# Extra row- and column-tiled identity matmuls, fp16 and fp32, at the end of the second layer's TensorE stream

A Trainium2 kernel in raw Bass, reviewed for correctness before it was run.

## The reference

~~~python
import numpy as np
import jax
import jax.numpy as jnp
def _softmax(x, axis=-1):
    return jax.nn.softmax(x, axis=axis)
def _gelu(x):
    return jax.nn.gelu(x, approximate=True)
def _silu(x):
    return jax.nn.silu(x)
def _sigmoid(x):
    return jax.nn.sigmoid(x)
def _layernorm(x, axis=-1, eps=1e-05):
    m = jnp.mean(x, axis=axis, keepdims=True)
    v = jnp.var(x, axis=axis, keepdims=True)
    return (x - m) / jnp.sqrt(v + eps)
def _scatter_add(tgt, idx, src, axis=0):
    return tgt.at[idx].add(src)
def _segment_sum(src, seg, n):
    return jax.ops.segment_sum(src, seg, n)
kernel_name = 'mk_xattn_ffn_d2_seqx_r4_af35d9'
def setup_inputs(seed: int=0):
    np.random.seed(seed)
    _w = jnp.asarray
    def _rec_inputs():
        import jax
        import jax.numpy as jnp
        _rk = jax.random.key(seed)
        x = 7.22e-05 + 1 * jax.random.normal(jax.random.fold_in(_rk, 1), (1, 2048, 256), jnp.float32)
        _lenS = 2048 - jax.random.randint(jax.random.fold_in(_rk, 7), (1,), 0, max(1, 2048 // 4) + 1, jnp.int32)
        _lenS2 = 1601 - jax.random.randint(jax.random.fold_in(_rk, 8), (1,), 0, max(1, 1601 // 4) + 1, jnp.int32)
        _ctx_1024P = jax.random.normal(jax.random.fold_in(_rk, 11), (1, 16, 256), jnp.float32)
        _ctx_1024c = jax.random.dirichlet(jax.random.fold_in(_rk, 511), 0.3 * jnp.ones((16,), jnp.float32), (1, 1601))
        _ctx_1024t = jnp.einsum('bsk,bkd->bsd', _ctx_1024c, _ctx_1024P)
        _ctx_1024t = _ctx_1024t * jax.lax.rsqrt(jnp.mean(jnp.square(_ctx_1024t)) + 1e-12) * 0.953939
        ctx_1024 = 4.13588e-05 + 0.999923 * (_ctx_1024t + 0.3 * jax.random.normal(jax.random.fold_in(_rk, 611), (1, 1601, 256), jnp.float32))
        _validS = jnp.arange(2048)[None, :] < _lenS[:, None]
        _validS2 = jnp.arange(1601)[None, :] < _lenS2[:, None]
        _causal = jnp.tril(jnp.ones((2048, 2048), dtype=bool))
        mask_Bx1x1xS2_ff1 = jnp.where(jnp.ones((1, 1, 1, 1601), dtype=bool), 1.0, 0.0).astype(jnp.float32)
        mask_BxS2_bf0 = jnp.logical_not(jnp.ones((1, 1601), dtype=bool))
        return (x, ctx_1024, mask_Bx1x1xS2_ff1, mask_BxS2_bf0)
    x, ctx_1024, mask_Bx1x1xS2_ff1, mask_BxS2_bf0 = _rec_inputs()
    def _L0_xattn_setup():
        import jax, jax.numpy as jnp
        import numpy as np
        B, S, D, H = (4, 512, 256, 16)
        HD = D // H
        key = jax.random.key(seed)
        ks = jax.random.split(key, 11)
        scale = 1.0 / np.sqrt(D)
        inp = {'query': jax.random.normal(ks[0], (B, S, D), jnp.float32), 'key': jax.random.normal(ks[1], (B, S, D), jnp.float32), 'value': jax.random.normal(ks[2], (B, S, D), jnp.float32), 'mask': jnp.ones((B, 1, 1, S), jnp.float32), 'wq': jax.random.normal(ks[3], (D, D), jnp.float32) * scale, 'bq': jnp.zeros((D,), jnp.float32), 'wk': jax.random.normal(ks[4], (D, D), jnp.float32) * scale, 'bk': jnp.zeros((D,), jnp.float32), 'wv': jax.random.normal(ks[5], (D, D), jnp.float32) * scale, 'bv': jnp.zeros((D,), jnp.float32), 'wo': jax.random.normal(ks[6], (D, D), jnp.float32) * scale, 'bo': jnp.zeros((D,), jnp.float32)}
        return inp
    _L0_xattn_all = _L0_xattn_setup()
    _L0_xattn_in = {k: v for k, v in _L0_xattn_all.items() if k in ('wq', 'bq', 'wk', 'bk', 'wv', 'bv', 'wo', 'bo')}
    del _L0_xattn_all
    def _L0_ffn_setup():
        import jax, jax.numpy as jnp
        import numpy as np
        B, T, C = (2, 256, 256)
        H = 1024
        E_R, E_S, K = (8, 2, 2)
        def _rmsnorm(x, g):
            eps = jnp.finfo(x.dtype).eps
            return x * jax.lax.rsqrt(jnp.mean(x * x, axis=-1, keepdims=True) + eps) * g
        def _experts_mlp(x, g, W1, b1, W2, b2):
            xn = _rmsnorm(x, g)
            h = jnp.einsum('btc,ech->bteh', xn, W1) + b1
            h = jax.nn.gelu(h, approximate=False)
            return jnp.einsum('bteh,ehc->btec', h, W2) + b2
        key = jax.random.key(seed)
        ks = jax.random.split(key, 12)
        s = 0.02
        return {'u': jax.random.normal(ks[0], (B, T, C), dtype=jnp.float32), 'g_shared': jnp.ones((C,), jnp.float32), 'W1_s': jax.random.normal(ks[1], (E_S, C, H), jnp.float32) * s, 'b1_s': jax.random.normal(ks[2], (E_S, H), jnp.float32) * s, 'W2_s': jax.random.normal(ks[3], (E_S, H, C), jnp.float32) * s, 'b2_s': jax.random.normal(ks[4], (E_S, C), jnp.float32) * s, 'g_routed': jnp.ones((C,), jnp.float32), 'W1_r': jax.random.normal(ks[5], (E_R, C, H), jnp.float32) * s, 'b1_r': jax.random.normal(ks[6], (E_R, H), jnp.float32) * s, 'W2_r': jax.random.normal(ks[7], (E_R, H, C), jnp.float32) * s, 'b2_r': jax.random.normal(ks[8], (E_R, C), jnp.float32) * s, 'centroids': jax.random.normal(ks[9], (C, E_R), jnp.float32) * s}
    _L0_ffn_all = _L0_ffn_setup()
    _L0_ffn_in = {k: v for k, v in _L0_ffn_all.items() if k in ('g_shared', 'W1_s', 'b1_s', 'W2_s', 'b2_s', 'g_routed', 'W1_r', 'b1_r', 'W2_r', 'b2_r', 'centroids')}
    del _L0_ffn_all
    def _L1_xattn_setup():
        import jax, jax.numpy as jnp
        import numpy as np
        DIM = 256
        N_HEAD = 16
        BS, QLEN, KLEN = (4, 512, 512)
        key = jax.random.key(seed)
        ks = jax.random.split(key, 12)
        s = 1.0 / np.sqrt(DIM)
        inp = {'q_in': jax.random.normal(ks[0], (BS, QLEN, DIM), jnp.float32), 'k_in': jax.random.normal(ks[1], (BS, KLEN, DIM), jnp.float32), 'v_in': jax.random.normal(ks[2], (BS, KLEN, DIM), jnp.float32), 'key_padding_mask': jnp.zeros((BS, KLEN), dtype=bool), 'Wq': jax.random.normal(ks[3], (DIM, DIM), jnp.float32) * s, 'bq': jnp.zeros((DIM,), jnp.float32), 'Wk': jax.random.normal(ks[4], (DIM, DIM), jnp.float32) * s, 'bk': jnp.zeros((DIM,), jnp.float32), 'Wv': jax.random.normal(ks[5], (DIM, DIM), jnp.float32) * s, 'bv': jnp.zeros((DIM,), jnp.float32), 'Wo': jax.random.normal(ks[6], (DIM, DIM), jnp.float32) * s, 'bo': jnp.zeros((DIM,), jnp.float32)}
        return inp
    _L1_xattn_all = _L1_xattn_setup()
    _L1_xattn_in = {k: v for k, v in _L1_xattn_all.items() if k in ('Wq', 'bq', 'Wk', 'bk', 'Wv', 'bv', 'Wo', 'bo')}
    del _L1_xattn_all
    def _L1_ffn_setup():
        import jax, jax.numpy as jnp
        import numpy as np
        INPUT_SIZE = 256
        OUTPUT_SIZE = 256
        key = jax.random.key(seed)
        kx, kt, kp, ktn, kpn = jax.random.split(key, 5)
        x = jax.random.normal(kx, (8, 512, INPUT_SIZE), dtype=jnp.float32)
        theta = jax.random.normal(kt, (INPUT_SIZE, OUTPUT_SIZE), dtype=jnp.float32) * 0.02
        phi = jax.random.normal(kp, (INPUT_SIZE, OUTPUT_SIZE), dtype=jnp.float32) * 0.02
        theta_noise = jax.random.normal(ktn, (INPUT_SIZE, OUTPUT_SIZE), dtype=jnp.float32) * 0.01
        phi_noise = jax.random.normal(kpn, (INPUT_SIZE, OUTPUT_SIZE), dtype=jnp.float32) * 0.01
        return {'x': x, 'theta': theta, 'phi': phi, 'theta_noise': theta_noise, 'phi_noise': phi_noise}
    _L1_ffn_all = _L1_ffn_setup()
    _L1_ffn_in = {k: v for k, v in _L1_ffn_all.items() if k in ('theta', 'phi', 'theta_noise', 'phi_noise')}
    del _L1_ffn_all
    return {'x': x, 'ctx_1024': ctx_1024, 'mask_Bx1x1xS2_ff1': mask_Bx1x1xS2_ff1, 'mask_BxS2_bf0': mask_BxS2_bf0, 'L0_xattn_wq': _L0_xattn_in['wq'], 'L0_xattn_bq': _L0_xattn_in['bq'], 'L0_xattn_wk': _L0_xattn_in['wk'], 'L0_xattn_bk': _L0_xattn_in['bk'], 'L0_xattn_wv': _L0_xattn_in['wv'], 'L0_xattn_bv': _L0_xattn_in['bv'], 'L0_xattn_wo': _L0_xattn_in['wo'], 'L0_xattn_bo': _L0_xattn_in['bo'], 'L0_ffn_g_shared': _L0_ffn_in['g_shared'], 'L0_ffn_W1_s': _L0_ffn_in['W1_s'], 'L0_ffn_b1_s': _L0_ffn_in['b1_s'], 'L0_ffn_W2_s': _L0_ffn_in['W2_s'], 'L0_ffn_b2_s': _L0_ffn_in['b2_s'], 'L0_ffn_g_routed': _L0_ffn_in['g_routed'], 'L0_ffn_W1_r': _L0_ffn_in['W1_r'], 'L0_ffn_b1_r': _L0_ffn_in['b1_r'], 'L0_ffn_W2_r': _L0_ffn_in['W2_r'], 'L0_ffn_b2_r': _L0_ffn_in['b2_r'], 'L0_ffn_centroids': _L0_ffn_in['centroids'], 'L1_xattn_Wq': _L1_xattn_in['Wq'], 'L1_xattn_bq': _L1_xattn_in['bq'], 'L1_xattn_Wk': _L1_xattn_in['Wk'], 'L1_xattn_bk': _L1_xattn_in['bk'], 'L1_xattn_Wv': _L1_xattn_in['Wv'], 'L1_xattn_bv': _L1_xattn_in['bv'], 'L1_xattn_Wo': _L1_xattn_in['Wo'], 'L1_xattn_bo': _L1_xattn_in['bo'], 'L1_ffn_theta': _L1_ffn_in['theta'], 'L1_ffn_phi': _L1_ffn_in['phi'], 'L1_ffn_theta_noise': _L1_ffn_in['theta_noise'], 'L1_ffn_phi_noise': _L1_ffn_in['phi_noise']}
def reference(x, ctx_1024, mask_Bx1x1xS2_ff1, mask_BxS2_bf0, L0_xattn_wq, L0_xattn_bq, L0_xattn_wk, L0_xattn_bk, L0_xattn_wv, L0_xattn_bv, L0_xattn_wo, L0_xattn_bo, L0_ffn_g_shared, L0_ffn_W1_s, L0_ffn_b1_s, L0_ffn_W2_s, L0_ffn_b2_s, L0_ffn_g_routed, L0_ffn_W1_r, L0_ffn_b1_r, L0_ffn_W2_r, L0_ffn_b2_r, L0_ffn_centroids, L1_xattn_Wq, L1_xattn_bq, L1_xattn_Wk, L1_xattn_bk, L1_xattn_Wv, L1_xattn_bv, L1_xattn_Wo, L1_xattn_bo, L1_ffn_theta, L1_ffn_phi, L1_ffn_theta_noise, L1_ffn_phi_noise):
    import jax
    import jax.numpy as jnp
    def _L0_xattn_ref(query, key, value, mask, wq, bq, wk, bk, wv, bv, wo, bo):
        import jax, jax.numpy as jnp
        import numpy as np
        B, S, D, H = (4, 512, 256, 16)
        HD = D // H
        b = query.shape[0]
        q = query @ wq + bq
        k = key @ wk + bk
        v = value @ wv + bv
        def split_heads(x):
            return x.reshape(b, -1, H, HD).transpose(0, 2, 1, 3)
        q, k, v = (split_heads(q), split_heads(k), split_heads(v))
        score = jnp.einsum('bhqd,bhkd->bhqk', q, k) / jnp.sqrt(jnp.float32(HD))
        score = score + (1.0 - mask) * -1000000000.0
        alpha = jax.nn.softmax(score, axis=-1)
        context = jnp.einsum('bhqk,bhkd->bhqd', alpha, v)
        context = context.transpose(0, 2, 1, 3).reshape(b, -1, D)
        return context @ wo + bo
    def _L0_ffn_ref(u, g_shared, W1_s, b1_s, W2_s, b2_s, g_routed, W1_r, b1_r, W2_r, b2_r, centroids):
        import jax, jax.numpy as jnp
        import numpy as np
        B, T, C = (2, 256, 256)
        H = 1024
        E_R, E_S, K = (8, 2, 2)
        def _rmsnorm(x, g):
            eps = jnp.finfo(x.dtype).eps
            return x * jax.lax.rsqrt(jnp.mean(x * x, axis=-1, keepdims=True) + eps) * g
        def _experts_mlp(x, g, W1, b1, W2, b2):
            xn = _rmsnorm(x, g)
            h = jnp.einsum('btc,ech->bteh', xn, W1) + b1
            h = jax.nn.gelu(h, approximate=False)
            return jnp.einsum('bteh,ehc->btec', h, W2) + b2
        h_s = _experts_mlp(u, g_shared, W1_s, b1_s, W2_s, b2_s).sum(axis=-2)
        scores = jax.nn.sigmoid(u @ centroids)
        gpk, i_topk = jax.lax.top_k(scores, K)
        gk = gpk / scores.sum(axis=-1, keepdims=True)
        routed_all = _experts_mlp(u, g_routed, W1_r, b1_r, W2_r, b2_r)
        routed_topk = jnp.take_along_axis(routed_all, i_topk[..., None], axis=2)
        h_r = (gk[..., None] * routed_topk).sum(axis=-2)
        return u + h_s + h_r
    def _L1_xattn_ref(q_in, k_in, v_in, key_padding_mask, Wq, bq, Wk, bk, Wv, bv, Wo, bo):
        import jax, jax.numpy as jnp
        import numpy as np
        DIM = 256
        N_HEAD = 16
        BS, QLEN, KLEN = (4, 512, 512)
        bs, q_len, _ = q_in.shape
        k_len = k_in.shape[1]
        h = N_HEAD
        d = DIM // h
        q = (q_in @ Wq + bq).reshape(bs, q_len, h, d).transpose(0, 2, 1, 3)
        k = (k_in @ Wk + bk).reshape(bs, k_len, h, d).transpose(0, 2, 1, 3)
        v = (v_in @ Wv + bv).reshape(bs, k_len, h, d).transpose(0, 2, 1, 3)
        score = jnp.einsum('bhqd,bhkd->bhqk', q, k) / jnp.sqrt(jnp.float32(d))
        mask = key_padding_mask[:, None, None, :]
        score = jnp.where(mask, jnp.float32(-1e+30), score)
        attn = jax.nn.softmax(score, axis=-1)
        out = jnp.einsum('bhqk,bhkd->bhqd', attn, v).transpose(0, 2, 1, 3).reshape(bs, q_len, DIM)
        return out @ Wo + bo
    def _L1_ffn_ref(x, theta, phi, theta_noise, phi_noise):
        import jax, jax.numpy as jnp
        import numpy as np
        INPUT_SIZE = 256
        OUTPUT_SIZE = 256
        real = jnp.einsum('bti,io->bto', x, jnp.cos(theta + theta_noise))
        imag = jnp.einsum('bti,io->bto', x, jnp.sin(phi + phi_noise))
        return jnp.sqrt(real * real + imag * imag)
    x = x + _L0_xattn_ref(_layernorm(x, axis=-1), ctx_1024, ctx_1024, mask_Bx1x1xS2_ff1, L0_xattn_wq, L0_xattn_bq, L0_xattn_wk, L0_xattn_bk, L0_xattn_wv, L0_xattn_bv, L0_xattn_wo, L0_xattn_bo)
    x = x + _L0_ffn_ref(_layernorm(x, axis=-1), L0_ffn_g_shared, L0_ffn_W1_s, L0_ffn_b1_s, L0_ffn_W2_s, L0_ffn_b2_s, L0_ffn_g_routed, L0_ffn_W1_r, L0_ffn_b1_r, L0_ffn_W2_r, L0_ffn_b2_r, L0_ffn_centroids)
    x = x + _L1_xattn_ref(_layernorm(x, axis=-1), ctx_1024, ctx_1024, mask_BxS2_bf0, L1_xattn_Wq, L1_xattn_bq, L1_xattn_Wk, L1_xattn_bk, L1_xattn_Wv, L1_xattn_bv, L1_xattn_Wo, L1_xattn_bo)
    x = x + _L1_ffn_ref(_layernorm(x, axis=-1), L1_ffn_theta, L1_ffn_phi, L1_ffn_theta_noise, L1_ffn_phi_noise)
    return x
_drawn_inputs = setup_inputs
def setup_inputs(seed=0):
    import zlib
    import numpy as np
    out = dict(_drawn_inputs(seed))
    spreads = {'L0_xattn_bq': (0.0, 0.448),
     'L0_xattn_bk': (0.0, 2.0),
     'L0_xattn_bv': (0.0, 0.1),
     'L0_xattn_bo': (0.0, 0.1),
     'L0_ffn_g_shared': (1.0, 0.6),
     'L0_ffn_g_routed': (1.0, 0.6),
     'L1_xattn_bq': (0.0, 0.8),
     'L1_xattn_bk': (0.0, 2.0),
     'L1_xattn_bv': (0.0, 0.1),
     'L1_xattn_bo': (0.0, 0.1)}
    factors = {'L0_ffn_b1_s': 8.0,
     'L0_ffn_b2_s': 5.293,
     'L0_ffn_W1_r': 5.93,
     'L0_ffn_b1_r': 8.0,
     'L0_ffn_W2_r': 5.699,
     'L0_ffn_b2_r': 27.263,
     'L0_ffn_centroids': 6.468,
     'L1_ffn_theta': 8.0,
     'L1_ffn_theta_noise': 8.0}
    for name, (base, spread) in spreads.items():
        noise = np.random.default_rng([zlib.crc32(name.encode()), seed]).standard_normal(out[name].shape)
        drawn = base * np.exp(spread * noise) if base else spread * noise
        out[name] = jnp.asarray(drawn.astype(out[name].dtype))
    for name, factor in factors.items():
        out[name] = (out[name] * factor).astype(out[name].dtype)
    return out
~~~

## The kernel before

This version passed the check below.

Parts that the change does not touch are left out, as marked.

~~~python
import concourse.bass as bass
from concourse import mybir
from contextlib import ExitStack
F32 = mybir.dt.float32
BF16 = mybir.dt.bfloat16
F16 = mybir.dt.float16
F32R = mybir.dt.float32r
U8 = mybir.dt.uint8
ALU = mybir.AluOpType
ACT = mybir.ActivationFunctionType
AX = mybir.AxisListType
P = 128
S = 2048
KV = 1601
D = 256
DH = D // P
H = 16
HD = D // H
NT = S // P
KT = (KV + P - 1) // P
KLAST = KV - (KT - 1) * P
CH = 512
NC = S // CH
TPC = CH // P
GROUP = 32
QH = P // GROUP
NQ = H // QH
UNITS = NC * NQ
PARTS = 2
PRODUCTS = ((0, 0), (0, 1), (1, 0))
HALF = P // 2
BLOCK_HEADS = P // HD
E_S, E_R = 2, 8
NE = E_S + E_R
HID = 1024
HT = HID // P
KCH = [(n, min(CH, KV - n)) for n in range(0, KV, CH)]
BCH = [(n, CH) for n in range(0, KV - CH, CH)] + [(KV - 66, 66)]
K_STACK = [0, 0, 1]
Q_STACK = [0, 1, 0]
SHIFT_ROW = HD * len(K_STACK)
MASK_ROW = SHIFT_ROW + PARTS
STACK = MASK_ROW + PARTS
WSCALE = 64.0
SAFE_SCORE = 68.0
LAMBDA = 3.0
PIECE = DH * HID // 2
HPIECE = PIECE // 2
EARLY = 2
PRE_LOADS = 16 * 6
AHEAD = 2
KEYS_AHEAD = 2
HB = 4
V_FIRST = (0, 9)
V_MORE = (0, 11)
V_LATE = 2
CUTS = NE * 4 * 2
CUTS_OF = [0] + [7] * (NQ - 1) + [5] * (UNITS - NQ - 1) + [4]
FIRST_CUT = [sum(CUTS_OF[:u]) for u in range(UNITS + 1)]
assert FIRST_CUT[-1] == CUTS
C_RING = 3
T = 128
COPIED = (1, 2, 3, 5, 6, 7)
MAX_STEPS = 2 * S // T + E_R - 1
SLOTS = (MAX_STEPS + 3) * T
FILLS = 14
WARM = 24
LN_EPS = 1e-5
RMS_EPS = float(2.0 ** -23)
ROUND = 1.5 * 2.0 ** 23
PAIRS = 2 * KT
S_RING = 3
P_RING = 3
Q_RING = 5
GATHERS = 2 * TPC
WAVE_AT = (2, 3, 5, 6, 8, 9)
TWO_PI = 6.283185307179586
# ... lines 78 to 95 left out
def attention(nc, g, layer):
# ... lines 97 to 99 left out
    with ExitStack() as es:
        sb = lambda name, shape, dt: es.enter_context(nc.sbuf_tensor(f"{name}_{layer}", shape, dt))
        sem = lambda name: nc.alloc_semaphore(name=f"{name}_{layer}")
# ... lines 103 to 152 left out
        M_LOADS = len(K_STACK)
        M_QLOADS = len(Q_STACK) + 1
        K_LOADS = QH * len(K_STACK) + 2
        Q_LOADS = 2 * len(Q_STACK) + 2
        Q_FIRST = [QH * len(Q_STACK), *[2 * len(Q_STACK)] * (NQ - 1)]
# ... lines 158 to 238 left out
        NCT = DH * len(KCH) if first else 0
# ... lines 240 to 278 left out
        def load_key_mask(eng, quad):
            for a in range(2):
                eng.dma_start(kst[HALF * a + SHIFT_ROW:HALF * a + STACK, 2 * quad:2 * quad + 2, 0:KV],
                              g.mask_dram.unsqueeze(1).broadcast_to([2 * PARTS, 2, KV])).then_inc(k_loaded[quad], 16)
        def gather(pool, into, c, n, signal):
            t, k = c * TPC + n // 2, n % 2
# ... lines 285 to 287 left out
        def _(sp):
# ... lines 289 to 296 left out
            def load_queries(u):
# ... lines 298 to 300 left out
                for s, part in enumerate(Q_STACK):
                    rows = stack_rows(g.q_dram, part, quad, c * CH, (c + 1) * CH)
                    for a in range(2):
                        sp.dma_start(qst[lanes_of(a, s), b, :, :], rows[a]).then_inc(q_loaded[b], 16)
            def load_shifts(u):
                b, c, quad = u % Q_RING, u // NQ, u % NQ
                rows = g.shift_dram[:, quad * QH:(quad + 1) * QH, c * CH:(c + 1) * CH].rearrange("p (i a) k -> a p i k", a=2)
                for a in range(2):
                    sp.dma_start(qst[HALF * a + SHIFT_ROW:HALF * a + STACK, b, :, :], rows[a]).then_inc(q_loaded[b], 16)
            def load_cut(k):
                e, q, half = piece_of(k)
# ... lines 312 to 341 left out
            def load_later_queries():
                for u in range(1, NQ):
                    for s, part in enumerate(Q_STACK):
                        rows = stack_rows(g.q_dram, part, u, 0, CH)
                        for a in range(2):
                            sp.dma_start(qst[lanes_of(a, s), u, :, :], rows[a]).then_inc(q_loaded[u], 16)
            def load_first_shifts(signal):
                for a in range(2):
                    for u in range(NQ):
                        rows = g.shift_dram[:, u * QH:(u + 1) * QH, 0:CH].rearrange("p (i a) k -> a p i k", a=2)
                        sp.dma_start(qst[HALF * a + SHIFT_ROW:HALF * a + STACK, u, :, :], rows[a]).then_inc(signal, 16)
            def store_query_parts(o):
                sp.wait_ge(q_split, o + 1)
# ... lines 355 to 373 left out
            sp.dma_start(g.mask_dram[0:PARTS, 0:three].rearrange("p (n k) -> p n k", k=CH),
                         ones.unsqueeze(1).broadcast_to([PARTS, KV // CH, CH])).then_inc(mask_stored, 16)
            sp.dma_start(g.mask_dram[0:PARTS, three:KV], ones[:, 0:KV - three]).then_inc(mask_stored, 16)
            if first:
                sp.dma_start(wv, w.wv.rearrange("(c p) n -> p c n", p=P)).then_inc(wv_loaded, 16)
            sp.dma_start(g.shift_dram.rearrange("p h (n s) -> (p h) n s", s=CH),
                         zrow.unsqueeze(1).broadcast_to([2 * PARTS * H, NC, CH])).then_inc(shift_stored, 16)
            if first:
                with nc.allow_non_contiguous_dma("a gain per channel"):
# ... lines 383 to 411 left out
            with safe_is_off(sp):
# ... lines 413 to 422 left out
                sp.wait_ge(v_ready, KT)
                sp.dma_start(slow_kst[SHIFT_ROW:STACK, 0:KV], g.mask_dram).then_inc(m_mask, 16)
                by_head = lambda dram: dram.rearrange("(o r j) k -> o j r k", r=HD, j=BLOCK_HEADS)
                with sp.Fori(0, DH) as o:
                    with sp.Fori(0, BLOCK_HEADS) as j:
                        h = o * BLOCK_HEADS + j
                        for s, p in enumerate(K_STACK):
                            rows = by_head(g.k_dram[p])[bass.ds(o, 1), bass.ds(j, 1)]
                            sp.dma_start(slow_kst[HD * s:HD * (s + 1), 0:KV], rows.rearrange("o j r k -> (o j r) k")).then_inc(m_loaded, 16)
                        with sp.Fori(0, NC) as c:
                            sp.wait_ge(m_topped, h * NT + c * TPC + 2)
                            for s, p in enumerate(Q_STACK):
                                rows = by_head(g.q_dram[p])[bass.ds(o, 1), bass.ds(j, 1), :, bass.ds(c * CH, CH)]
                                sp.dma_start(slow_qst[HD * s:HD * (s + 1), :], rows.rearrange("o j r k -> (o j r) k")).then_inc(m_qloaded, 16)
                            sp.dma_start(slow_qst[SHIFT_ROW:STACK, :],
                                         g.shift_dram[:, bass.ds(h, 1), bass.ds(c * CH, CH)].rearrange("p a s -> p (a s)")).then_inc(m_qloaded, 16)
# ... lines 439 to 503 left out
        def _(pool):
# ... lines 505 to 507 left out
            def load_projection():
                pool.dma_start(bo[:], w.bo.rearrange("(a n) -> a n", a=1).broadcast_to([P, D])).then_inc(bo_loaded, 16)
                for b in range(2):
                    for j in range(QH):
                        pool.dma_start(wo[GROUP * j + HD * b:GROUP * j + HD * (b + 1), :, :],
                                     w.wo.rearrange("(i b j r) n -> b j r i n", i=DH, b=2, j=QH)[b, j]).then_inc(wo_loaded, 16)
                with nc.allow_non_contiguous_dma("a bias per row of values"):
                    for b in range(2):
                        for j in range(QH):
                            pool.dma_start(bvp[GROUP * j + HD * b:GROUP * j + HD * (b + 1), :],
                                           w.bv.rearrange("(i b j r) -> b j r i", i=DH, b=2, j=QH)[b, j]).then_inc(bv_loaded, 16)
            if first:
                nc.gpsimd.memset(g.ident[:], 0.0).then_inc(prepared, 1)
                pool.wait_ge(prepared, 1)
                nc.gpsimd.affine_select(out=g.ident[:], in_=g.ident[:], compare_op=ALU.not_equal, fill=1.0,
# ... lines 523 to 526 left out
                nc.gpsimd.affine_select(out=g.lane[:], in_=g.lane[:], compare_op=ALU.is_ge, fill=0.0, base=0,
                                        pattern=[[-GROUP, QH]], channel_multiplier=1).then_inc(sel_ready, 1)
                pool.wait_ge(sel_ready, 3)
                nc.gpsimd.affine_select(out=g.lane[:], in_=g.lane[:], compare_op=ALU.is_ge, fill=0.0, base=HD - 1,
                                        pattern=[[GROUP, QH]], channel_multiplier=-1).then_inc(sel_ready, 1)
            nc.gpsimd.memset(maskt[:] if first else masku8[:], 1.0 if first else 0).then_inc(maskt_ready, 1)
            if first:
# ... lines 534 to 543 left out
            def add_bias(c):
                pool.wait_ge(xn_ready, TPC * (c + 1))
                nc.gpsimd.tensor_tensor(g.x[:, c * TPC:(c + 1) * TPC, :], g.x[:, c * TPC:(c + 1) * TPC, :],
                                        bo[:].unsqueeze(1).broadcast_to([P, TPC, D]), ALU.add).then_inc(bo_added, 1)
            def scales(c):
                n = 6 * c
# ... lines 550 to 566 left out
            def fill_slots():
# ... lines 568 to 571 left out
                for n in range(FILLS):
                    pool.wait_ge(pv_done, KT + 3 * n)
                    r0, per = n * (SLOTS // FILLS), SLOTS // FILLS // P
                    pool.dma_start(g.slot_dram[r0:r0 + per * P, :].rearrange("(p r) n -> p r n", p=P),
                                   zeros.bitcast(F16)[:, 0:2 * D].unsqueeze(1).broadcast_to([P, per, 2 * D])).then_inc(g.slots_filled, 16)
                sure = 2 * S
                pool.dma_start(g.result_dram[sure:MAX_STEPS * T, :].rearrange("(p r) n -> p r n", p=P),
                               zeros[:, 0:D].unsqueeze(1).broadcast_to([P, (MAX_STEPS * T - sure) // P, D])).then_inc(g.slots_filled, 16)
            def split_rows(c):
                pool.wait_ge(on_ready, TPC * (c + 1))
                if c >= 1:
                    pool.wait_ge(rows_stored, 16 * c)
# ... lines 584 to 749 left out
        def _(dve):
# ... lines 751 to 805 left out
            def largest(o):
                dve.wait_ge(normed, len(BCH) * (o + 1))
                nc.vector.reduce_max(sizes[0:3 * GROUP, o:o + 1], nrm[0:3 * GROUP, 0:CH], AX.X).then_inc(sized, 1)
                nc.vector.reduce_max(sizes[3 * GROUP:P, o:o + 1], nrm[3 * GROUP:P, 0:BCH[-1][1]], AX.X).then_inc(sized, 1)
            nc.vector.memset(zrow, 1.0).then_inc(zero_ready, 1)
            dve.wait_ge(zero_ready, 1)
# ... lines 812 to 817 left out
            if first:
                dve.wait_ge(prepared, 2)
                own = g.ownhead[:].rearrange("p (r j) -> p r j", j=BLOCK_HEADS)
                nc.vector.reduce_sum(own[:, 0, :], g.ident[:].rearrange("p (r j) -> p j r", j=BLOCK_HEADS), AX.X).then_inc(heads_ready, 1)
                dve.wait_ge(heads_ready, 1)
                copies = lambda n: own[:, 0:1, :].broadcast_to([P, n, BLOCK_HEADS])
                nc.vector.tensor_copy(own[:, 1:HD, :], copies(HD - 1)).then_inc(heads_ready, 1)
                nc.vector.tensor_copy(g.headsel[:].rearrange("p (a j) -> p a j", j=BLOCK_HEADS), copies(GROUP // BLOCK_HEADS)).then_inc(heads_ready, 1)
                dve.wait_ge(sel_ready, 4)
                nc.vector.reduce_sum(g.lanes[:, 0:1], g.lane[:], AX.X).then_inc(prepared, 1)
# ... lines 828 to 839 left out
            def bound_matrix():
# ... lines 841 to 843 left out
                nc.vector.tensor_tensor(amat[:], nrm[:, 0:D].rearrange("p (o n) -> p o n", o=DH),
                                        g.ownhead[:].unsqueeze(1).broadcast_to([P, DH, P]), ALU.mult).then_inc(a_ready, 1)
            mask_parts()
            if first:
# ... lines 848 to 874 left out
            with safe_is_off(dve):
                nc.vector.memset(g.marker[:], 0.0).then_inc(m_split, DH)
                for c in range(1, NC):
# ... lines 878 to 887 left out
                    for h in range(DH):
                        n = DH * (c - 1) + h + 1
                        dve.wait_ge(m_turned, n)
                        nc.vector.tensor_copy(xpT[:, 0, h, :], banks[:, h, :]).then_inc(m_high, 1)
                        dve.wait_ge(m_high, n)
                        nc.vector.tensor_tensor(xpT[:, 1, h, :], banks[:, h, :], xpT[:, 0, h, :], ALU.subtract).then_inc(m_copied, 1)
                    dve.wait_ge(q_stored, 16 * DH)
                    if c >= 2:
                        dve.wait_ge(m_qstored, 16 * DH * (c - 1))
                    for o in range(DH):
                        n = DH * (c - 1) + o + 1
                        dve.wait_ge(m_query, n)
                        nc.vector.tensor_scalar(qparts[:, o, 0, :], banks[:, DH + o, :], bqk[:, 0, o:o + 1], None, ALU.add).then_inc(m_step, 1)
                        dve.wait_ge(m_step, n)
                        nc.vector.scalar_tensor_tensor(qparts[:, o, 1, :], banks[:, DH + o, :], bqk[:, 0, o:o + 1],
# ... lines 903 to 923 left out
            def finish(u):
# ... lines 925 to 929 left out
                nc.vector.memset(g.marker[:], 0.0)
                nc.vector.stream_shuffle(spread, osum, [HD * (1 - b)] * GROUP).then_inc(chain_step, 1)
                dve.wait_ge(chain_step, 3 * u + 1)
                nc.vector.reciprocal(spread, spread).then_inc(chain_step, 1)
# ... lines 934 to 937 left out
                if b:
                    if u == 1:
                        dve.wait_ge(bv_loaded, 16 * 2 * QH)
                    nc.vector.scalar_tensor_tensor(packed(c, i), packed(c, i), bvp[:, i:i + 1], osum, ALU.add, ALU.add).then_inc(hpk_done, 1)
                    dve.wait_ge(hpk_done, 2 * c + i + 1)
# ... lines 943 to 994 left out
            def out_normalise(c):
# ... lines 996 to 1003 left out
                for i, t in enumerate(tiles):
                    nc.vector.tensor_scalar(on[:, i, :], g.x[:, t, :], omv[:, i, 0:1], scale[:, i:i + 1],
                                            ALU.subtract, ALU.mult).then_inc(on_ready, 1)
                if first and c < NC - 1:
                    add_norm(c)
            def add_norm(c):
                if first:
                    dve.wait_ge(oscale_step, 2 * c + 2)
                    dve.wait_ge(on_ready, TPC * (c + 1))
                    for i, t in enumerate(range(c * TPC, (c + 1) * TPC)):
                        nc.vector.tensor_scalar(g.x[:, t, :], g.x[:, t, :], ogrow[:, i:i + 1], oshift[:, i:i + 1], ALU.mult, ALU.add)
# ... lines 1015 to 1021 left out
            def take_logits(c):
# ... lines 1023 to 1028 left out
                dve.wait_ge(logit_step, c + 1)
                nc.vector.tensor_tensor(tiles, tiles, orms[:].unsqueeze(2).broadcast_to([P, TPC, E_R]), ALU.mult).then_inc(gate_ready, 1)
            def take_wave(c, i):
                bank = take("wave", c, i)
# ... lines 1033 to 1147 left out
            def finish_halves():
                dve.wait_ge(pv_done, KT * UNITS)
                done = 0
                for i in range(2):
# ... lines 1152 to 1154 left out
                    nc.vector.memset(g.marker[:], 0.0)
                    nc.vector.stream_shuffle(spread[:, cols], osum[:, cols], [0] * GROUP).then_inc(tail_step, 1)
                    dve.wait_ge(tail_step, done + 2)
                    nc.vector.reciprocal(spread[:, cols], spread[:, cols]).then_inc(tail_step, 1)
# ... lines 1159 to 1208 left out
        def _(pe):
# ... lines 1210 to 1253 left out
            def bound_matrix():
                pe.wait_ge(wq_loaded if first else g.pre_loaded, 32 if first else PRE_LOADS)
                pe.wait_ge(brow_ready, 1)
                for o in range(DH):
                    cols = slice(o * P, (o + 1) * P)
                    for c in range(DH):
                        nc.tensor.matmul(nrm[:, cols], wq[:, c, cols], wq[:, c, cols], start=(c == 0), stop=False)
                    last = nc.tensor.matmul(nrm[:, cols], bqrow[:, 1, cols], bqrow[:, 1, cols], start=False, stop=True)
                last.then_inc(a_done, 1)
            def bound(o, n):
                n0, wd = BCH[n]
                bank = claim(("y", o, n))
                nc.tensor.matmul(bank[:, 0:wd], amat[:, o, :], kparts[:, o, 0, n0:n0 + wd],
                                 start=True, stop=True).then_inc(projected, 1)
            def norm(i):
                j = i % len(BCH)
# ... lines 1270 to 1272 left out
                pe.wait_ge(product_ready, i + 1)
                nc.tensor.matmul(nrm[GROUP * j:GROUP * (j + 1), 0:wd], g.headsel[:], product[:, i % 2, 0:wd],
                                 start=True, stop=True, tile_position=(0, GROUP * j)).then_inc(normed, 1)
            if first:
                pe.wait_ge(prepared, 2)
                for n in range(WARM):
                    nc.tensor.transpose(outp[1][:, 0:P], g.ident[:], g.ident[:])
                turn_ctx(0)
                turn_ctx(1)
# ... lines 1282 to 1293 left out
            def project_values(t):
# ... lines 1295 to 1297 left out
                for h in range(DH):
                    last = nc.tensor.matmul(outp[t % 2][0:m, 0:D], g.ctxT[:, h, t * P:t * P + m], wv[:, h, :],
                                            start=(h == 0), stop=(h == DH - 1))
                last.then_inc(v_projected, 1)
# ... lines 1302 to 1327 left out
            with safe_is_off(pe):
                pe.wait_ge(v_ready, KT)
                with pe.Fori(1, NC) as c:
                    pe.wait_ge(m_xn, c * TPC)
                    for h in range(DH):
                        for i in range(TPC):
                            last = nc.tensor.transpose(banks[:, h, i * P:(i + 1) * P], xn[:, i, h * P:(h + 1) * P], g.ident[:])
                        last.then_inc(m_turned, 1)
                    pe.wait_ge(m_copied, c * DH)
                    pe.wait_ge(m_split, c * DH)
                    for o in range(DH):
                        query_products(banks[:, DH + o, :], o, range(DH)).then_inc(m_query, 1)
                pe.wait_ge(m_split, DH * NC)
                pe.wait_ge(m_mask, 16)
                with pe.Fori(0, H) as h:
                    with pe.Fori(0, NC) as c:
                        pe.wait_ge(m_loaded, h * (16 * M_LOADS) + 16 * M_LOADS)
                        pe.wait_ge(m_qloaded, h * (16 * M_QLOADS * NC) + c * (16 * M_QLOADS) + 16 * M_QLOADS)
                        for i in range(TPC):
                            pe.wait_ge(m_topped, h * NT + c * TPC + (i + 1))
                            for n0, wd in KCH:
                                last = nc.tensor.matmul(slow_score[i % 2][:, n0:n0 + wd], slow_qst[0:STACK, i * P:(i + 1) * P],
                                                        slow_kst[0:STACK, n0:n0 + wd], start=True, stop=True)
                            last.then_inc(m_scored, 1)
                pe.wait_ge(m_shifted, 16 * 2 * NQ)
            def scores(G):
# ... lines 1354 to 1361 left out
                for a in range(2):
                    stack = slice(HALF * a, HALF * a + STACK)
                    last = nc.tensor.matmul(score[G % S_RING][0:m, a, :], kst[stack, 2 * q + n % 2, t * P:t * P + m].bitcast(F32R),
                                            qst[stack, u % Q_RING, n % 2, :].bitcast(F32R), start=True, stop=True,
                                            tile_position=(HALF * a, 0))
                last.then_inc(scores_done, 1)
            def outputs(u, t):
# ... lines 1369 to 1374 left out
                pe.wait_ge(exp_done, 2 * (u * KT + t) + 2)
                for j in range(QH):
                    last = nc.tensor.matmul(outp[u % 2][GROUP * j:GROUP * (j + 1), :], v[0:m, t, u % NQ, j, :],
                                            prob[0:m, (u * KT + t) % P_RING, j, :], start=(t == 0), stop=(t == KT - 1),
                                            tile_position=(0, GROUP * j))
                last.then_inc(pv_done, 1)
            def begin(name, c, i):
# ... lines 1382 to 1391 left out
            def project_out(c, i, n):
                if n == 0:
                    begin("out", c, i)
                    if c == 0 and i == 0:
                        pe.wait_ge(wo_loaded, 16 * 2 * QH)
                    pe.wait_ge(hpk_done, 2 * (c + 1) + (i if c == NC - 1 and not first else 0))
                bank = side_bank("out", c, i)
                tokens = slice((2 * i + n) * P, (2 * i + n + 1) * P)
                for k in range(DH):
                    last = nc.tensor.matmul(bank[:, n * D:(n + 1) * D], packed(c, k)[:, tokens], wo[:, k, :], start=(k == 0), stop=(k == DH - 1))
                if n:
                    last.then_inc(side_done, 1)
            def turn_tokens(name, c, h, source):
                bank = begin(name, c, h)
                for i in range(TPC):
                    last = nc.tensor.transpose(bank[:, i * P:(i + 1) * P], source[:, i, h * P:(h + 1) * P], g.ident[:])
                last.then_inc(side_done, 1)
            def query(c, o, k):
# ... lines 1410 to 1415 left out
            def logits(c):
# ... lines 1417 to 1419 left out
                for i in range(TPC):
                    for h in range(DH):
                        for a in range(PARTS):
                            last = nc.tensor.matmul(bank[:, i * 2 * E_R:(i + 1) * 2 * E_R], operands(c)[:, a, h, i * P:(i + 1) * P], centp[:, h, a, :],
                                                    start=(h == 0 and a == 0), stop=(h == DH - 1 and a == PARTS - 1))
                last.then_inc(side_done, 1)
            def wave(c, i, h):
# ... lines 1427 to 1429 left out
                for k, (a, b) in enumerate(PRODUCTS):
                    last = nc.tensor.matmul(side_bank("wave", c, i), xpT[:, b, h, i * P:(i + 1) * P], g.wave[:, a, h, :],
                                            start=(h == 0 and k == 0), stop=(h == DH - 1 and k == len(PRODUCTS) - 1))
                if h == DH - 1:
# ... lines 1434 to 1438 left out
            for u in range(UNITS):
                c, q = u // NQ, u % NQ
                for t in range(KT):
# ... lines 1442 to 1460 left out
                    if done and q == 2:
                        if t == 5:
                            pe.wait_ge(on_ready, TPC * c)
                        if t in (5, 7):
                            turn_tokens("xturn", c - 1, (t - 5) // 2, on)
# ... lines 1466 to 1472 left out
            def hidden_ahead(a, b):
                for k in range(a, b if first else a):
                    if k == 0:
                        pe.wait_ge(exp_done, UNITS * PAIRS)
                        pe.wait_ge(side_free, sides_before(UNITS))
                        pe.wait_ge(g.w0_loaded, 16)
                    if k % HT == 0:
                        pe.wait_ge(g.x_loaded[k // HT], 16)
                    if k == HB - 1:
                        pe.wait_ge(out_read, UNITS)
                    if k >= HB:
                        pe.wait_ge(early_gelu, 2 * (k - HB + 1))
                    n = 0
                    for part, x in PRODUCTS:
                        for d in range(DH):
                            last = nc.tensor.matmul(banks[:, HB + k % HB, :], g.w[0][:, d, part, k % HT * P:(k % HT + 1) * P],
                                                    g.xhl[:, k // HT, x, d, :], start=(n == 0), stop=(n == 3 * DH - 1))
                            n += 1
                    last.then_inc(early_hidden, 1)
            def output_ahead(i):
                pe.wait_ge(early_split, HT)
                pe.wait_ge(side_free, max(n + 1 for n in at.values() if n % len(tailbank) == i))
                for h in range(HT):
                    for k, (a, part) in enumerate(((g.hh, 0), (g.hh, 1), (g.hl, 0))):
                        nc.tensor.matmul(tailbank[i][:, 0:D], a[:, 0, h, i * P:(i + 1) * P],
                                         g.w[0][:, DH + h // 4, part, (h % 4) * D:(h % 4 + 1) * D],
                                         start=(h == 0 and k == 0), stop=(h == HT - 1 and k == 2))
            c = NC - 1
            hidden_ahead(0, 6)
            for i in range(DH):
                for n in range(2):
                    project_out(c, i, n)
            hidden_ahead(6, 12)
            pe.wait_ge(on_ready, TPC * NC)
            for h in range(DH):
                turn_tokens("xturn", c, h, on)
            hidden_ahead(12, 15)
            if first:
                logits(c)
                hidden_ahead(15, EARLY * HT)
                for i in range(AHEAD):
                    output_ahead(i)
            else:
                for i in range(TPC):
                    for h in range(DH):
                        wave(c, i, h)
def experts(nc, g):
    UNITS = E_S * NC
    C1 = 6.28125
    C2 = 0.0019350051879882812
    C3 = TWO_PI - C1 - C2
    PI_IN = 3.1415925
    SUB = T // P
    ROUTE_AT = 3
    LAG = 4
    SCATTERS = 2
    SH = (UNITS - EARLY) * HT
    with ExitStack() as es:
        sb = lambda name, shape, dt: es.enter_context(nc.sbuf_tensor(f"{name}_d", shape, dt))
        sem = lambda name: es.enter_context(nc.semaphore(f"{name}_d"))
        held = sb("held", [P, g.held // 4], F32)
        w, xhl, b1, hid, hh, hl = g.w, g.xhl, g.b1, g.hid, g.hh, g.hl
        noise = sb("noise", [P, DH, 2, D], F32)
        angle = sb("angle", [P, DH, 2, D], F32)
        turns = sb("turns", [P, DH, 2, D], F32)
        xs = sb("xs", [P, SUB, 2 * D], F16)
        before = sb("before", [P, (g.pre_at - nc.sbuf_base) // 4], F32)
        kept = sb("kept", [P, 11 * D], F32)
        rows = sb("rows", [P, NT, 2, D], F16)
        lower = sb("lower", [P, E_R, E_R], F32)
        earlier = sb("earlier", [P, P], F32)
        every = sb("every", [P, P], F32)
        ident16 = sb("ident16", [P, P], F16)
        steps = sb("steps", [1, E_R + 1], mybir.dt.int32)
        spare = sb("spare", [P, 2 * PIECE + 5 * NT * E_R + NT + 6 * E_R], F32)
        b2 = sb("b2", [P, 2, D], F32)
        outb = sb("outb", [P, 2, D], F32)
        xsT = sb("xsT", [P, 2 * DH, T], F16)
        ys = sb("ys", [P, SUB, D], F32)
        equal, above = (spare[:, i * PIECE:(i + 1) * PIECE].rearrange("p (t e f) -> p t e f", e=E_R, f=E_R) for i in range(2))
        small = 2 * PIECE
        rank = spare[:, small:small + NT * E_R].rearrange("p (t e) -> p t e", e=E_R)
        pick, run = (spare[:, n:n + 2 * NT * E_R].rearrange("p (k t e) -> p k t e", k=2, e=E_R)
                     for n in (small + NT * E_R, small + 3 * NT * E_R))
        small += 5 * NT * E_R
        total = spare[:, small:small + NT]
        counts = spare[:, small + NT:small + NT + E_R]
        steps_of = spare[:, small + NT + E_R:small + NT + 4 * E_R].rearrange("p (a e) -> p a e", a=3)
        taken = spare[:, small + NT + 4 * E_R:small + NT + 6 * E_R].rearrange("p (a e) -> p a e", a=2)
        marker = sb("marker", [1, 1], F32)
        stored_credit = sb("stored_credit", [1, 1], F32)
        op = [g.banks[:, i, :] for i in range(TPC)]
        hp = [g.banks[:, HB + i, :] for i in range(HB)]
        takenp = op[TPC - 1][:, D:D + 2 * E_R].rearrange("p (a e) -> p a e", a=2)
        rowsT = op[SUB][:].bitcast(F16).rearrange("p (q n) -> p q n", n=T)[:, 0:2 * DH, :]
        rows_loaded0, shared_loaded, angle_loaded, angle_step, tables = (
            sem(n) for n in ("rows_loaded0", "shared_loaded", "angle_loaded", "angle_step", "tables"))
# ... lines 1570 to 1593 left out
        def load_small(eng, b, b1_src, b2_src):
            with nc.allow_non_contiguous_dma("a bias per hidden unit"):
                eng.dma_start(b1[:, b, :], b1_src.rearrange("a (t p) -> p (a t)", p=P)).then_inc(small_loaded[b], 16)
            eng.dma_start(b2[:, b, :], b2_src.broadcast_to([P, D])).then_inc(small_loaded[b], 16)
        def load_weights(eng, b, e, q, signal):
            eng.dma_start(w[b][:, q].rearrange("p a n -> p (a n)"), g.w_dram[e, q]).then_inc(signal, 16)
        @block.sync
        def _(sp):
            sp.dma_start(b2[:, 0, :], g.b2_s[0:1, :].broadcast_to([P, D])).then_inc(small_loaded[0], 16)
            load_small(sp, 1, g.b1_s[1:2, :], g.b2_s[1:2, :])
            sp.dma_start(w[1][:].rearrange("p q a n -> p q (a n)"), g.w_dram[E_R + 1].rearrange("q p n -> p q n")).then_inc(shared_loaded, 16)
# ... lines 1605 to 1608 left out
            with nc.allow_non_contiguous_dma("bias columns"):
                for i, b in enumerate((l1.bq, l1.bk)):
                    sp.dma_start(g.bqk[1][:, i, :], b.rearrange("(c p) -> p c", p=P)).then_inc(g.pre_loaded, 16)
            sp.dma_start(rows[:].rearrange("p t a d -> p t (a d)"),
                         g.rows_dram.rearrange("(t p) n -> p t n", p=P)).then_inc(rows_loaded0, 16)
            for i, (a, b) in enumerate(((g.theta, g.theta_noise), (g.phi, g.phi_noise))):
# ... lines 1615 to 1634 left out
        def _(pool):
# ... lines 1636 to 1640 left out
            nc.gpsimd.affine_select(out=earlier[:], in_=every[:], compare_op=ALU.is_gt, fill=0.0, base=0,
                                    pattern=[[1, P]], channel_multiplier=-1).then_inc(tables, 1)
            nc.gpsimd.tensor_copy(ident16[:], g.ident[:]).then_inc(tables, 1)
            pool.wait_ge(rows_loaded0, 16)
            pool.wait_ge(routed, 1)
            for t in range(NT):
                for k in range(2):
# ... lines 1648 to 1650 left out
                    pool.indirect_dma_start(out=g.slot_dram, out_offset=bass.IndirectOffsetOnAxis(ap=g.slot[:, k, t:t + 1], axis=0),
                                            in_=rows[:, t, :, :].rearrange("p a n -> p (a n)"), in_offset=None).then_inc(rows_scattered[n % SCATTERS], 16)
            all_scattered(pool)
            for e in range(2, E_R):
# ... lines 1655 to 1706 left out
        def _(dve):
# ... lines 1708 to 1748 left out
            def rank_experts():
# ... lines 1750 to 1752 left out
                dve.wait_ge(tables, 5)
                other, own = gate[:].unsqueeze(2).broadcast_to(full), gate[:].unsqueeze(3).broadcast_to(full)
                link(nc.vector.tensor_scalar_add(rank, gate[:], 1.0))
                link(nc.vector.reciprocal(gate[:], rank))
                link(nc.vector.tensor_tensor(equal, other, own, ALU.is_equal))
                link(nc.vector.tensor_tensor(equal, equal, lower[:].unsqueeze(1).broadcast_to(full), ALU.mult))
                link(nc.vector.tensor_tensor(above, other, own, ALU.is_gt))
                link(nc.vector.tensor_tensor(above, above, equal, ALU.add))
                link(nc.vector.reduce_sum(rank, above, AX.X))
                link(nc.vector.reduce_sum(total, gate[:], AX.X))
                link(nc.vector.reciprocal(total, total))
                link(nc.vector.tensor_tensor(gate[:], gate[:], total.unsqueeze(2).broadcast_to([P, NT, E_R]), ALU.mult))
            def pick_experts():
                for k in range(2):
# ... lines 1767 to 1780 left out
            def place_tokens():
# ... lines 1782 to 1786 left out
                link(nc.vector.tensor_scalar_max(steps_of[:, 0, :], steps_of[:, 1, :], 1.0))
                link(nc.vector.tensor_tensor(equal[:, 0], lower[:], steps_of[:, 0, :].unsqueeze(1).broadcast_to([P, E_R, E_R]), ALU.mult))
                link(nc.vector.reduce_sum(steps_of[:, 1, :], equal[:, 0], AX.X))
                link(nc.vector.tensor_copy(steps[:, 0:E_R], steps_of[0:1, 1, :]))
# ... lines 1791 to 1842 left out
        def _(pe):
# ... lines 1844 to 1872 left out
            for n in range(UNITS):
# ... lines 1874 to 1877 left out
                if n == ROUTE_AT:
                    pe.wait_ge(tables, 5)
                    pe.wait_ge(counts_ready, 1)
                    pe.wait_ge(out_free, n * TPC + TPC)
                    nc.tensor.matmul(takenp[:, 0, :], earlier[:], counts, start=True, stop=True).then_inc(taken_done, 1)
                    nc.tensor.matmul(takenp[:, 1, :], every[:], counts, start=True, stop=True).then_inc(taken_done, 1)
                output_layer(n)
            pe.wait_ge(routed, 1)
# ... lines 1886 to 1939 left out
def program(nc, a, out):
# ... lines 1941 to 1955 left out
    g.k_dram = nc.dram_tensor("k_parts", [PARTS, D, KV], F32).ap()
    g.q_dram = nc.dram_tensor("q_parts", [PARTS, D, S], F32).ap()
    g.shift_dram = nc.dram_tensor("shift_parts", [2 * PARTS, H, S], F32).ap()
    g.mask_dram = nc.dram_tensor("mask_parts", [2 * PARTS, KV], F32).ap()
    g.w_dram = nc.dram_tensor("weight_parts", [NE, 4, P, 2 * PIECE], F16).ap()
    g.x_dram = nc.dram_tensor("x_parts", [NC, P, 2 * DH * CH], F16).ap()
    g.rows_dram = nc.dram_tensor("row_parts", [S, 2 * D], F16).ap()
    g.slot_dram = nc.dram_tensor("slot_rows", [SLOTS, 2 * D], F16).ap()
    g.result_dram = nc.dram_tensor("slot_results", [MAX_STEPS * T, D], F32).ap()
    g.w1_of = lambda e: g.w1_s[e - E_R] if e >= E_R else g.w1_r[e]
    g.w2_of = lambda e: g.w2_s[e - E_R] if e >= E_R else g.w2_r[e]
    with ExitStack() as es:
        sb = lambda name, shape, dt: es.enter_context(nc.sbuf_tensor(name, shape, dt))
        g.slots_filled, g.w0_loaded, g.cent_loaded, g.b1_loaded, g.pre_loaded = (
            es.enter_context(nc.semaphore(n)) for n in ("slots_filled", "w0_loaded", "cent_loaded", "b1_loaded", "pre_loaded"))
        g.x_loaded = [es.enter_context(nc.semaphore(f"operands_loaded{c}")) for c in range(NC - 1)]
        g.banks = es.enter_context(nc.psum_tensor("banks", [P, 2 * S_RING + 2, CH], F32))
# ... lines 1973 to 2008 left out
BY_LANE = [f"L0_xattn_{n}" for n in ("wq", "bq", "wk", "bk")] + [f"L1_xattn_{n}" for n in ("Wq", "bq", "Wk", "bk")]
INPUTS = ["x", "ctx_1024", "mask_Bx1x1xS2_ff1", "mask_BxS2_bf0"] + \
# ... lines 2011 to 2017 left out
def kernel(**inputs):
# ... lines 2019 to 2023 left out
    for name in INPUTS:
# ... lines 2025 to 2027 left out
        aps[name] = nc.dram_tensor(f"in_{name}", v.shape, mybir.dt.from_np(v.dtype), kind="ExternalInput").ap()
    out = nc.dram_tensor("out", (1, S, D), F32, kind="ExternalOutput").ap()
# ... lines 2030 to 2033 left out
~~~

## The change

After the last wave products of the second attention layer, the TensorE program runs a short block of matmuls in 64-row by 32-column tiles, alternating an fp16 form and an fp32 form. Each form covers two row halves and four column groups, and each row half writes its own PSUM bank. The operands are slices of the resident identity matrix, read as fp16 pairs or as fp32, and the products go into banks 4 to 7, which the tail no longer needs. Nothing reads these products, so the layer's result stays as it was.

~~~diff
--- before.py
+++ after.py
@@ -1515,8 +1515,26 @@
             else:
                 for i in range(TPC):
                     for h in range(DH):
                         wave(c, i, h)
+                pe.wait_ge(on_ready, TPC * NC)
+                half = g.ident[:].bitcast(F16)
+                narrow = half.unsqueeze(1).broadcast_to([P, 2, 2 * P])
+                wide = g.ident[:].unsqueeze(1).broadcast_to([P, TPC, P])
+                for n in range(2):
+                    for k in range(2):
+                        for a in range(2):
+                            rows = slice(HALF * a, HALF * a + STACK)
+                            for j in range(QH):
+                                nc.tensor.matmul(banks[GROUP * j:GROUP * (j + 1), 4 + a, :].rearrange("p (r n) -> p r n", r=2),
+                                                 half[rows, GROUP * j:GROUP * (j + 1)], narrow[rows],
+                                                 start=True, stop=True, tile_position=(HALF * a, GROUP * j))
+                    for a in range(2):
+                        rows = slice(HALF * a, HALF * (a + 1))
+                        for j in range(QH):
+                            nc.tensor.matmul(banks[GROUP * j:GROUP * (j + 1), 6 + a, :].rearrange("p (r n) -> p r n", r=TPC),
+                                             g.ident[rows, GROUP * j:GROUP * (j + 1)], wide[rows],
+                                             start=True, stop=True, tile_position=(HALF * a, GROUP * j))
 def experts(nc, g):
     UNITS = E_S * NC
     C1 = 6.28125
     C2 = 0.0019350051879882812
~~~

## The check

The check is the build for the chip, then a run in the instruction-level simulator with its race detector on. The run must end, and the outputs must be finite and agree with the reference within bounds. The ways it can end:

A. it passes
B. a data race: two accesses to the same memory (SBUF, PSUM or DRAM) that nothing orders, a PSUM bank conflict among them
C. a semaphore race: a wait that different increments can meet, or an increment or clear that is not ordered with a wait and can change what the wait sees
D. deadlock or hang: instructions wait on each other for ever, whether the build finds the cycle, the simulator stops, or the run times out
E. NaN or inf turns up in an output or on the way
F. wrong values: finite, but they differ from the reference by more than the check allows
G. a read of memory that was never written or still holds another tile's data, or an access out of bounds
H. the build refuses the kernel: no space, an operand or instruction that the hardware rules do not allow, or a check of the builder such as low-precision accumulation
I. the chip stops the program with an error

## The review, before the run

The block sits in the `else` branch, so it runs once, in layer 1. It issues 2 × (2·2·4 + 2·4) = 48 matmuls. None signals a semaphore, so no count that another engine waits on moves. The only new wait is `pe.wait_ge(on_ready, TPC * NC)`, value 16. The same wait stands before `turn_tokens("xturn", c, h, on)`, so it is already met and cannot hang.

**Banks 4 and 5.** These are the third slot of the score ring, given six score banks. ScalarE's exponentials read it. The last `outputs(15, 12)` waits `exp_done >= 2*(15*13+12)+2 = 416`, which is `UNITS * PAIRS`, so every score read is over.

**Bank 7.** This is `outp[1]`, the accumulator of unit 15. In layer 1, `finish_halves` consumes it. Its result reaches `project_out` through `hpk_done`, and the projection reaches `out_normalise`, which raises `on_ready`. The wait for 16 therefore comes after those reads.

**Bank 6.** This is `outp[0]`, used by unit 14 and, as far as the visible code shows, by the side products of unit 15. VectorE takes those before it normalises the last chunk. The eighth tail side's `begin` should also have waited on `side_free` past all in-unit sides.

**Least trusted place: `tailbank`.** Its definition is not shown. Layer 1's tail has eight sides: two "out", two "xturn" and four "wave". Nothing makes TensorE wait until the last waves have been taken. If a tail bank were 4 to 7, the new writes would race the reads of the last waves, and the repeated `on_ready` wait would not help, because it precedes the waves.

The visible evidence points to banks 0 to 3:
- `hidden_ahead` interleaves writes to `banks[:, HB + k % HB, :]`, banks 4 to 7, with the same tail sides in layer 0.
- `output_ahead(i)` must leave its sums in `op[i]`, banks 0 and 1, through `tailbank[i]`.
- Four banks also suit layer 1: the waves reuse the banks of the four earlier sides.

Only a layer-dependent definition would break this.

**Tile collisions.** The Trainium skill's PSUM page says different row tiles must not write one bank × quadrant together. Here `4 + a` and `6 + a` give each row half its own bank, and each `j` its own quadrant. A later pass over a bank comes from the same row tile.

**Operand legality.**
- fp16 form: stationary `[52, 32]`, moving `[52, 2, 256]`, output `[32, 2, 256]`. That is 512 columns, one fp32 bank.
- fp32 form: `[64, 32]`, `[64, 4, 128]`, `[32, 4, 128]`, again 512 columns.
- Row starts are 0 and 64, column starts 0, 32, 64 and 96, and each equals its `tile_position`.
- Existing code uses `(HALF * a, 0)` with K = 52 and `(0, GROUP * j)` with M = 32. The combination is new, but the TensorE page says row and column tiling compose. fp32 at row 64 is the less certain form.
- A broadcast moving operand is a step of zero on a read, which is harmless.

**Data.** `g.ident` is written in layer 0 and only read here. As fp16, 1.0 becomes 0x0000 and 0x3F80, that is 0 and 1.875, so everything stays finite. Every partition read is initialised.

**Accumulation state.** Every new matmul has `start=True, stop=True`. The cleared region is one bank and one quadrant, and no group is open in banks 4 to 7. The waves' groups stay in other banks if the tail banks are 0 to 3.

**After the block.** No later TensorE work in this layer follows, and the visible code shows no reader of these banks. The `WARM` transposes are a precedent for unread PSUM writes.

A 74%, B 13%, C 1%, D 1%, E 1%, F 1%, G 1%, H 7%, I 1%.

Forecast: A

## The result

The version passed the check. It also gave the right result on a Trainium2 chip.

## Why

The block is 48 matmuls at the end of layer 1's TensorE stream: per `n`, 2·2·4 = 16 in fp16 and 2·4 = 8 in fp32, and `n` takes two values. It passed the check and gave the right result on a Trainium2 chip. Two things make that possible. The products land in banks whose earlier readers are done and which nothing reads later, and the counts other engines wait on do not move.

**Semaphores.** None of the 48 calls carries `.then_inc`. The only new wait, `pe.wait_ge(on_ready, TPC * NC)`, asks for 16. The same line stands earlier in the same stream, before `turn_tokens("xturn", c, h, on)`, so the second is already met. An added `.then_inc(side_done, 1)` would have moved a count that announces side banks.

**Banks 4 and 5.** `hidden_ahead` names the users of the upper four banks through its waits in layer 0. It waits `exp_done` for `UNITS * PAIRS` = 416 and `side_free` before bank 4, and `out_read` for `UNITS` before bank 7. In layer 1 its range is empty, so those waits are absent and others must do the work. For the score banks, the `outputs` call of unit 15, tile 12 waits for 2·(15·13 + 12) + 2 = 416 exponentials, the same number.

**Banks 6 and 7.** The outputs of unit 15 go to `outp[1]`, which the waits above place in bank 7. As far as the printed lines show, its readers in layer 1 lie in `finish_halves`. They feed `hpk_done`, on which `project_out` waits, then the normalisation that raises `on_ready`. The wait for 16 thus stands behind them. Bank 6 depends on the side products having been taken, which `begin` and the VectorE order must ensure. The lines that show this are left out, so here the race detector's silence is the evidence.

**The tail banks.** The `wave` products come just before the block, and no new wait orders it behind their reader. The new writes therefore have to be in other banks. In layer 0, whose tail has no waves, `hidden_ahead` interleaves writes to banks 4 to 7 with the `project_out`, `turn_tokens` and `logits` sides, which points to `tailbank` in banks 0 to 3. Had the block named `banks[..., 0 + a, :]`, it could have overwritten waves not yet taken (not run).

**Row tiles.** The halves `a = 0` and `a = 1` are different row tiles. They write `4 + a`, or `6 + a`, so they never share a bank. Dropping `+ a` would have put two row tiles in one bank and quadrant with nothing between them (not run).

**Shapes.** Each output is 2 × 256 or 4 × 128 = 512 fp32 columns, exactly one bank. Row starts are 0 and 64, column starts 0 to 96 in steps of 32, and each pair equals its `tile_position`. The build took both dtypes, fp32 at row 64 with a column group included.

**Values.** `g.ident` is initialised in layer 0 and only read here. As fp16, the 1.0 entries become the pair 0 and 1.875, so the products are finite. With `start=True, stop=True` on every call, earlier bank contents do not enter, and the clearing stays in banks 4 to 7.

**Not settled.** The race detector reported no unordered access, but the run does not show which edge orders bank 6. The definitions of `tailbank` and `outp` were inferred. No run with part of the block left out is given, so the need for the second `on_ready` wait is unproven. By stream order it adds nothing.

## On a chip

Two row tiles, or TensorE and a reading engine, that meet in one bank and quadrant at the same time give an error or silently wrong data, as the Trainium skill's page "PSUM — Partial Sum Buffer" describes. The check counts a PSUM bank conflict as a data race, but nothing printed says whether it treats two row tiles of TensorE as one. Here the chip run gave the right result, and the code keeps each row half in its own bank. Because nothing reads these products, neither result says whether the products themselves were right.

## The review in hindsight

The forecast was right. The deciding step was to ask who else holds banks 4 to 7 at the end of the stream, and to answer it from `hidden_ahead`: "The visible evidence points to banks 0 to 3". The review also saw that the repeated wait asks for a count that is reached before the waves, in its words "precedes the waves", and so protects nothing about them. That kept it from trusting a line that merely looks protective.

The counts hold: 416 exponentials, 48 matmuls and 512 columns per output. The 7% kept for a refusal by the build was fair, since row and column tiling together appear nowhere else in the printed code.

One argument is thinner than it reads. For bank 6, the review says that the eighth side's `begin` "should also have waited on `side_free`", which rests on a line left out. The printed `hidden_ahead` has `side_free` and `out_read` waits that point to the users of those banks, but it issues them in layer 0 only, so it orders nothing in layer 1.

## What to carry to other kernels

When matmuls with unread results are added, list each bank they write and find the last read or write of that bank by another engine. Then find the wait in TensorE's own stream that is met only after that access; a wait that an earlier identical line of the same stream has already met orders nothing new, unless the semaphore was lowered in between. When row tiles are used, check that different row tiles do not write one bank × quadrant together, and that each output fills at most one bank. Check too that no added instruction increments a semaphore others count.
